# A change to a kernel

A Trainium2 kernel in raw Bass. Each change is traced through the code before it is run; then its result is given, and at the end why.

## The inputs

The reference program's inputs, by name, type and shape:

~~~text
L0_attn_x: float32 [2, 1024, 128]
L0_attn_Wq: float32 [6, 128, 128]
L0_attn_bq: float32 [6, 128]
L0_attn_Wk: float32 [6, 128, 128]
L0_attn_bk: float32 [6, 128]
L0_attn_Wv: float32 [6, 128, 128]
L0_attn_bv: float32 [6, 128]
L0_attn_Wo: float32 [6, 128, 128]
L0_attn_bo: float32 [6, 128]
L0_attn_W1: float32 [6, 128, 512]
L0_attn_b1: float32 [6, 512]
L0_attn_W2: float32 [6, 512, 128]
L0_attn_b2: float32 [6, 128]
L0_attn_ln1_g: float32 [6, 128]
L0_attn_ln1_b: float32 [6, 128]
L0_attn_ln2_g: float32 [6, 128]
L0_attn_ln2_b: float32 [6, 128]
L0_attn_lnf_g: float32 [128]
L0_attn_lnf_b: float32 [128]
L0_ffn_kernel: float32 [128, 128]
L0_ffn_bias: float32 [128]
L0_ffn_a: float32 [128, 16]
L0_ffn_b: float32 [16, 128]
~~~

## The kernel

This version passes the check below. Parts that the changes do not touch are left out, as marked.

~~~python
from contextlib import ExitStack
from itertools import groupby
import concourse.bass as bass
from concourse import mybir
F32 = mybir.dt.float32
F16 = mybir.dt.float16
BF16 = mybir.dt.bfloat16
ALU = mybir.AluOpType
ACT = mybir.ActivationFunctionType
AX_X = mybir.AxisListType.X
P = 128
L, B, T, D, HID, NH = 6, 2, 1024, 128, 512, 16
HD = D // NH
SETS = 4
AHEAD = 8
BUFS = 6
G = 32
BANK = 512
TILES = B * T // P
TB = T // P
HC = HID // P
KROWS = 101
MSCALE = 256.0
SCALE = float(HD) ** -0.5
# ... lines 25 to 31 left out
    plan, at = [], 0
# ... lines 33 to 36 left out
PLAN = plan_chunks()
CHUNKS = PLAN[-1][0] + 1
# ... lines 39 to 46 left out
    for free, run in groupby([not (f >> i) & 1 for i in range(bits - 1, -1, -1)] + [True] * 5):
# ... lines 48 to 52 left out
def packed(ap, f, bits):
    runs = [len(list(run)) for free, run in
            groupby([not (f >> i) & 1 for i in range(bits - 1, -1, -1)] + [True] * 5) if free]
    names = "abcdefgh"[:len(runs)]
    return ap.rearrange(f"p ({' '.join(names)}) -> p {' '.join(names)}",
# ... lines 58 to 79 stand in the diff
    places = {}
    if cur:
        free = [-1] * AHEAD + [i for i in range(END_AT) if tail or FLOW[i][0] != "f1"]
        for n, x in enumerate((u, c) for u in (1, 2, 3) for c in range(CHUNKS)):
# ... lines 84 to 89 left out
def products():
    places = {}
    for s in range(SETS):
        for c in range(CHUNKS):
# ... lines 94 to 97 left out
                i = max(i, last)
            places[s, c] = last = i
    return places
# ... lines 101 to 145 stand in the diff
    with ExitStack() as ctx:
        def sb(name, shape, dt=F32):
            return ctx.enter_context(nc.sbuf_tensor(name, shape, dt))
# ... lines 149 to 153 left out
        s2 = psum("s2", [P, 2, BANK])
        sums = psum("sums", [P, T])
        work = psum("work", [P, 2, BANK])
# ... lines 157 to 159 left out
        ht = sb("ht", [P, B * T])
        ysub = sb("ysub", [P, T])
        ylast = sb("ylast", [P, 1])
        csum = sb("csum", [P, T])
        q_hl = sb("q_hl", [P, 2, T], F16)
        k_hl = sb("k_hl", [P, 2, T], F16)
# ... lines 166 to 173 left out
        mxe = sb("mxe", [P, TB, SETS, 4, HD], F16)
        probs = sb("probs", [P, BUFS, BANK])
        plo = sb("plo", [P, BUFS, BANK], BF16)
        em = sb("em", [P, T])
        num = sb("num", [P, B, T])
        den = sb("den", [P, B, T])
        hid = sb("hid", [P, HC, T])
        qkv_sb = sb("qkv_sb", [P, 2, 3, D])
        acols_sb = sb("acols_sb", [P, 2, 2])
        wo_sb = sb("wo_sb", [P, D])
        w1_sb = sb("w1_sb", [P, HID])
        w2_sb = sb("w2_sb", [P, HC, D])
        tcols_sb = sb("tcols_sb", [P, 9])
        rows_sb = sb("rows_sb", [P, 6, D])
        lnf_sb = sb("lnf_sb", [P, 2, D])
        stats = sb("stats", [P, TB, 6])
# ... lines 190 to 195 stand in the diff
        masks_sb = sb("masks_sb", [P, 4 + 32 + 32])
        kext = sb("kext", [P, P], F16)
        nm = sb("nm", [P, T])
# ... lines 199 to 209 left out
        bv_col = tcols_sb[:, 0:1]
# ... lines 211 to 218 left out
        attn_w = (sem("attn_w0"), sem("attn_w1"))
        names = ["tail_w", "work_full", "work_free0", "work_free1", "hi_cast", "lo_cast",
                 "q_in0", "q_in1", "q_in2", "q_in3", "k_in0", "k_in1", "k_in2", "k_in3",
# ... lines 222 to 234 stand in the diff
            def __init__(self, cur, tail, nxt):
                self.order = work_order(cur is not None, tail is not None, nxt is not None)
            def bank(self, key):
                return work[:, self.order.index(key) % 2, :]
            def claim(self, eng, key):
                i = self.order.index(key)
                if i >= 2:
                    eng.wait_ge(work_free[i % 2], i // 2)
            def filled(self, eng, key):
                eng.wait_ge(work_full, self.order.index(key) + 1)
            def free(self, key):
                return work_free[self.order.index(key) % 2]
# ... lines 247 to 249 left out
        def phases(eng, run):
            def end(n):
                eng.sem_inc(phase_in, 1)
                eng.wait_ge(phase_out, n)
                eng.sem_inc(phase_begun, 1)
# ... lines 255 to 300 left out
            eng.wait_ge(pre, NPRE[step])
        def prev(eng, step):
            if NPRE[step] > 1:
# ... lines 304 to 310 stand in the diff
            return src[:, :, :, i, :], place
        block = ctx.enter_context(nc.Block())
        @block.sync
        def _(sp):
            for dst, src in ((fw_sb[:], fw), (fa_sb[:], fa), (fb_sb[0:16, :], fb), (ident_sb[:], ident),
# ... lines 316 to 321 left out
                sp.dma_start(dst, src).then_inc(consts_in, 16)
# ... lines 323 to 325 left out
            def attn_weights(b, l):
                one = bass.ds(l, 1)
                for i, src in enumerate((wq, wk, wv)):
                    sp.dma_start(qkv_sb[:, b, i, :], src[one, :, :].rearrange("a p n -> (a p) n")).then_inc(attn_w[b], 16)
                sp.dma_start(acols_sb[:, b, :], acols[one, :, :].rearrange("a p n -> (a p) n")).then_inc(attn_w[b], 16)
# ... lines 331 to 377 left out
        def _(pe):
            def transposes(b, g, dst):
                for i in range(4):
                    last = pe.transpose(dst[:, i * P:(i + 1) * P], xn[:, 4 * g + i, :], ident_sb[:])
                return last
# ... lines 383 to 391 left out
            def half_ffn(which, b):
                for g in range(2):
                    prev(pe, f"{which}{b}_t{g}")
                    transposes(b, g, work[:, g, :]).then_inc(pre, 1)
                for g in range(2):
                    prev(pe, f"{which}{b}_f{g}")
                    for i in range(4):
                        mm = pe.matmul(work[:, g, i * P:(i + 1) * P],
                                       ht[:, (b * TB + 4 * g + i) * P:][:, 0:P], weff[:],
                                       start=True, stop=True)
                    mm.then_inc(pre, 1)
            for b in range(B):
                half_ffn("in", b)
                for g in range(2):
                    prev(pe, f"ln{b}_t{g}")
                    transposes(b, g, work[:, g, :]).then_inc(pre, 1)
            def run(cur, tb, nxt, nl):
                W = Work(cur, tb, nxt)
                first = first_units(cur, nxt)
# ... lines 411 to 433 stand in the diff
                        rhs = q[:, q0:q0 + n] if f == 0 else queries(q, f, 5)
                        o = dst[:, at:at + n] if f == 0 else packed(dst[:, at:at + n], f, 5)
                        mm = pe.matmul(o, ks[0:nrows, u, f, :, :].rearrange("p s j -> p (s j)"), rhs,
                                       start=True, stop=True)
                    mm.then_inc(ready, 1)
                def first_pass(u, c):
                    n = first.index(u) * CHUNKS + c
                    if c == 0 and u != 1:
                        pe.wait_ge(q_in[u], 48)
                        pe.wait_ge(stack_ready, stack.index(u) + 1)
# ... lines 444 to 446 left out
                def second_pass(u, c):
# ... lines 448 to 450 left out
                    if n >= 2:
                        pe.wait_ge(p_ready, n - 1)
                    scores(u, c, s2[:, c % 2, :], P, s2_ready)
                def weigh(u, c):
# ... lines 455 to 461 left out
                    for k, weights in enumerate((high, plo[:, n % BUFS, :])):
                        for at, f, q0, cnt in in_chunk(c):
# ... lines 464 to 470 left out
                            for g in range(halves):
                                part = pr[:, g * (cnt // halves):(g + 1) * (cnt // halves)]
                                mm = pe.matmul(queries(sums[0:96, g * BANK:(g + 1) * BANK], f & 15, 4), lhs,
                                               packed(part, f & 15, 4), start=False, stop=True,
                                               skip_group_check=True)
                    mm.then_inc(pv_done, 1)
                def turn_max(u):
                    W.claim(pe, ("turn", u))
                    pe.wait_ge(max_step, (first.index(u) + 1) * NMAX)
                    o = W.bank(("turn", u)).bitcast(BF16)
                    for t in range(TB):
                        mm = pe.transpose(o[:, t * P:(t + 1) * P], mrun[:, u % 2, t * P:(t + 1) * P], ident_b[:])
                    mm.then_inc(work_full, 1)
                def extras(u):
                    pe.wait_ge(mx_ready, first.index(u) + 1)
                    W.claim(pe, ("e", u))
                    o = W.bank(("e", u))
                    for t in range(TB):
                        r = slice(96, P) if t < 4 else slice(64, 96)
# ... lines 490 to 542 stand in the diff
                for i, place in enumerate(FLOW):
                    if cur is not None and place[0] in range(SETS):
                        second_pass(*place)
                    for u, c in passes[i]:
                        first_pass(u, c)
# ... lines 548 to 576 stand in the diff
            after(pe, "consts")
            phases(pe, run)
# ... lines 579 to 581 left out
        def _(act):
            def run(cur, tb, nxt, nl):
# ... lines 584 to 597 stand in the diff
                    act.wait_ge(s1_ready, n + 1)
                    if c < 2:
                        dst = mrun[:, u % 2, c * BANK:(c + 1) * BANK]
                    else:
# ... lines 602 to 604 left out
                        dst = sc[:, k % 3, 0:used]
                    act.copy(dst, s1[:, c % 2, 0:used]).then_inc(s1_free, 1)
                def exp_scores(u, c):
# ... lines 608 to 612 left out
                    act.activation(probs[:, n % BUFS, 0:used], s2[:, c % 2, 0:used], ACT.Exp,
                                   scale=SCALE).then_inc(p_ready, 1)
                def take_sums(u):
                    act.wait_ge(pv_done, (u + 1) * CHUNKS)
                    r = slice(32 * u, 32 * u + 32)
                    act.copy(num[r, cur, :], sums[32:64, :]).then_inc(pv_evac, 1)
                    act.copy(den[r, cur, :], sums[64:96, :]).then_inc(pv_evac, 1)
                def extras(u):
                    W.filled(act, ("e", u))
                    n = first.index(u)
                    act.copy(qs[96:P, u, 0:BANK], W.bank(("e", u))[96:P, :])
# ... lines 624 to 638 stand in the diff
                    act.activation(hid[:, c, g * BANK:(g + 1) * BANK], W.bank(("f1", i)), ACT.Gelu,
# ... lines 640 to 657 stand in the diff
                    act.copy(place(0), src).then_inc(vb_hi, 1)
                passes = passes_at(cur, tb, nxt)
                for u, c in passes[-1]:
                    copy_scores(u, c)
                for i, place in enumerate(FLOW):
# ... lines 663 to 667 left out
                        copy_scores(u, c)
                    if cur is not None:
# ... lines 670 to 690 stand in the diff
                    act.wait_ge(pv_evac, 2 * SETS)
                    for g in range(2):
# ... lines 693 to 696 left out
        def _(pool):
            steps = [0]
            def done(ins):
                steps[0] += 1
# ... lines 701 to 706 stand in the diff
                pool.tensor_tensor(rstd[:], rstd[:], mhalf[:], ALU.pow).then_inc(out_sem, 1)
            def outer_rsqrt(name):
# ... lines 709 to 714 left out
            def run(cur, tb, nxt, nl):
                steps[0] = 0
                def split_weights(u, c):
                    n = u * CHUNKS + c
                    pool.wait_ge(pv_done, n - BUFS + 1)
                    pool.wait_ge(p_ready, n + 1)
                    used = sum(x[-1] for x in in_chunk(c))
                    w = probs[:, n % BUFS, 0:used]
                    high = w.bitcast(BF16).rearrange("p (n two) -> p n two", two=2)[:, :, 1]
                    pool.tensor_tensor(plo[:, n % BUFS, 0:used], w, high, ALU.subtract).then_inc(lo_pool, 1)
                def finish_attention():
# ... lines 726 to 732 stand in the diff
                        done(pool.tensor_tensor(rows_sb[:, 3, :], rows_sb[:, 3, :], rows_sb[:, 1, :], ALU.add))
                    hb = h[:, tb * TB:(tb + 1) * TB, :]
                    done(pool.tensor_tensor(hb, hb, rows_sb[:, 0:1, :].to_broadcast([P, TB, D]), ALU.add))
                    pool.sem_inc(h_ready, 1)
                def norm(k):
                    pool.wait_ge(mv_ready, k + 1)
                    rsqrt(lambda: None, rstd_ready, None)
                def affine(k):
                    hb = h[:, tb * TB:(tb + 1) * TB, :]
                    pool.wait_ge(xn_ready, k + 1)
                    done(pool.tensor_tensor(hb, xn[:], rows_sb[:, 2 + 2 * k:3 + 2 * k, :].to_broadcast([P, TB, D]), ALU.mult))
                    done(pool.tensor_tensor(hb, hb, rows_sb[:, 3 + 2 * k:4 + 2 * k, :].to_broadcast([P, TB, D]), ALU.add))
                    pool.sem_inc(h_ready, 1)
                def subset_sums(bit):
                    src = ht[:, cur * T:(cur + 1) * T] if bit == 0 else ysub[:]
                    vs = src.rearrange("p (a two c) -> p a two c", two=2, c=1 << bit)
                    vy = ysub[:].rearrange("p (a two c) -> p a two c", two=2, c=1 << bit)
                    if bit == 0:
                        pool.tensor_copy(vy[:, :, 0, :], vs[:, :, 0, :])
                    done(pool.tensor_tensor(vy[:, :, 1, :], vs[:, :, 1, :], vs[:, :, 0, :], ALU.add))
                def complements():
                    done(pool.tensor_copy(ylast[:], ysub[:, T - 1:T]))
                    pool.tensor_scalar(ysub[:], ysub[:], -1.0, ylast[:], ALU.mult, ALU.add).then_inc(y_ready, 1)
# ... lines 756 to 784 stand in the diff
            for b in range(B):
                outer_rsqrt(f"fin{b}")
# ... lines 787 to 789 left out
        def _(dve):
            steps = [0]
            def done(ins):
                steps[0] += 1
                ins.then_inc(dve_step, 1)
                dve.wait_ge(dve_step, steps[0])
            def tile_stats(b):
                for t in range(TB):
                    ins = dve.bn_stats(stats[:, t, :], h[:, b * TB + t, :])
                done(ins)
                for t in range(TB):
                    ins = dve.bn_aggr(mv[:, t, :], stats[:, t, :])
                return ins
# ... lines 803 to 832 left out
            def turned(name, b):
                for g in range(2):
                    after(dve, f"{name}_t{g}")
                    dve.tensor_copy(ht[:, b * T + g * BANK:][:, 0:BANK], work[:, g, :]).then_inc(pre, 1)
# ... lines 837 to 867 left out
            dve.sem_inc(pre, 1)
            dve.sem_clear(dve_step)
            def run(cur, tb, nxt, nl):
                W = Work(cur, tb, nxt)
                first = first_units(cur, nxt)
# ... lines 873 to 888 stand in the diff
                        ins = dve.tensor_scalar(ks[0:96, u, :, i, :],
                                                kst[0:96, u % 2, :].rearrange("p (g j) -> p g j", g=G),
                                                head_of_row[0:96, i:i + 1], None, ALU.mult)
                    ins.then_inc(stack_ready, 1)
                def running_max(u, c):
                    dve.wait_ge(s1_free, first.index(u) * CHUNKS + c + 1)
                    k = first.index(u) * (CHUNKS - 2) + c - 2
                    n = max_steps(k - 1) if k else 0
                    for at, f, q0, cnt in in_chunk(c):
# ... lines 898 to 900 left out
                        dve.tensor_tensor(m, packed(sc[:, k % 3, at:at + cnt], f, 5), m, ALU.max).then_inc(max_step, 1)
                        n += 1
                def split_weights(u, c):
                    n = u * CHUNKS + c
                    if n >= BUFS:
                        dve.wait_ge(pv_done, n - BUFS + 1)
                    dve.wait_ge(p_ready, n + 1)
                    used = sum(x[-1] for x in in_chunk(c))
                    w = probs[:, n % BUFS, 0:used]
                    high = w.bitcast(BF16).rearrange("p (n two) -> p n two", two=2)[:, :, 1]
                    dve.tensor_tensor(plo[:, n % BUFS, 0:used], w, high, ALU.subtract).then_inc(lo_dve, 1)
                def add_sums(u):
                    dve.wait_ge(pv_evac, 2 * u + 1)
                    r = slice(32 * u, 32 * u + 32)
                    dve.tensor_tensor(num[r, cur, :], sums[0:32, :], num[r, cur, :], ALU.add).then_inc(num_sum, 1)
                def row_max(u):
                    W.filled(dve, ("turn", u))
                    done(dve.tensor_reduce(mt[:], W.bank(("turn", u)).bitcast(BF16).rearrange("p (th j) -> p th j", j=32),
                                           AX_X, ALU.max))
                    dve.sem_inc(W.free(("turn", u)), 1)
                    v = mx[:, :, 5:9]
                    done(dve.scalar_tensor_tensor(v, mt[:].rearrange("p (t h) -> p t h", h=4), -1.0 / MSCALE,
                                                  floor_q.rearrange("p (t h) -> p t h", h=4), ALU.mult, ALU.min))
                    dve.tensor_copy(mxe[:, :, u, :, :], v.unsqueeze(3).to_broadcast([P, TB, 4, HD])).then_inc(mx_ready, 1)
                def ratio(c):
                    if c == 0:
                        dve.wait_ge(em_min, 1)
# ... lines 928 to 952 stand in the diff
                def low_values(j):
# ... lines 954 to 963 stand in the diff
                for i, place in enumerate(FLOW):
                    if cur is not None and place[0] in range(SETS) and not by_pool(*place):
                        split_weights(*place)
                    for u, c in passes[i]:
                        if c >= 2:
                            running_max(u, c)
                    for u in first:
                        if i == row_at[u]:
                            row_max(u)
                    if cur is not None:
                        for u in range(SETS):
# ... lines 975 to 1001 stand in the diff
                hb = h[:, b * TB:(b + 1) * TB, :]
                prev(dve, f"fin{b}_mv")
# ... lines 1004 to 1006 left out
                dve.tensor_tensor(hb, xn[:], lnf_sb[:, 1:2, :].to_broadcast([P, TB, D]), ALU.add).then_inc(pre, 1)
                after(dve, f"fin{b}_h")
                dve.tensor_tensor(hb, hb, x1[:, b * TB:(b + 1) * TB, :], ALU.add).then_inc(pre, 1)
# ... lines 1010 to 1063 left out
~~~

## The check

Each version is built for the chip and then run in the instruction-level simulator with its race detector on. The run must end, and the outputs must be finite and agree with the reference within bounds. A version can fail by a data race, a semaphore race, a deadlock, NaN or inf, wrong values, a read of memory that it has not written, or a refusal by the build. The simulator fills memory that was never written with NaN and refuses most reads of bytes that still belong to an earlier tile. The race detector takes semaphore waits and drains, with what follows from them, as order. Queue order serves between TensorE's matmuls and transposes, except in the row-tile case below; on another engine it does not order a compute instruction's write after an earlier compute instruction's read, whatever the distance. It also counts as data races, when nothing orders them, two engines on one PSUM bank and 32-partition quadrant, reads included; two matmuls from different row tiles of one tiling mode into one bank and quadrant; and two Pool instructions in which different Q7 cores both read or both write the same 16 partitions, the cores being counted from each operand's start partition. A wait on an engine's compute instruction covers its earlier compute instructions. Most reads of SBUF or PSUM bytes last written under another tensor's name are refused, padding included.

## Change 1, to the kernel above

~~~diff
--- before.py
+++ after.py
@@ -58,22 +58,21 @@
                         **{k: 1 << n for k, n in zip(names, runs)})
 LAG = 2
 EVAC = 4
-FLOW = [(s, c) for s in (0, 1) for c in range(CHUNKS)]
-MLP_AT = len(FLOW)
-FLOW += [("f1", i) for i in range(2 * HC)]
-FLOW += [(s, c) for s in (2, 3) for c in range(CHUNKS)]
+FLOW = [(s, c) for s in range(SETS) for c in range(CHUNKS)]
+MLP_AT = FLOW.index((1, 5))
+FLOW[MLP_AT:MLP_AT] = [("f1", i) for i in range(2 * HC)]
 END_AT = len(FLOW)
 FLOW += [("end", i) for i in range(CHUNKS + 8)]
-AT_RATIO, AT_OUTPUT, AT_STATS_1 = (0, 2), (0, 14), (1, 0)
-AT_NORM_1, AT_TURN_1 = (1, 3), (1, 6)
-AT_MLP_2, AT_STATS_2, AT_NORM_2, AT_TURN_2 = (2, 6), (2, 8), (2, 10), (2, 13)
-AT_EM, AT_MASKED, AT_PROJECT = (2, 15), (3, 1), (3, 1)
-AT_SPREAD = {2: (0, 5), 3: (1, 5), 0: (3, 6), 1: ("end", 0)}
-START_0 = (3, 8)
+AT_RATIO, AT_BIAS, AT_OUTPUT, AT_STATS_1 = (0, 1), (0, 8), (0, 10), (0, 11)
+AT_NORM_1, AT_TURN_1 = (0, 15), (1, 2)
+AT_MLP_2, AT_STATS_2, AT_NORM_2, AT_TURN_2 = (1, 6), (1, 14), (2, 1), (2, 4)
+AT_EM, AT_MASKED, AT_PROJECT = (2, 14), (3, 0), (2, 6)
+START_0 = (2, 14)
+AT_BITS = [(0, 6), (0, 7), (0, 8), (0, 9), (1, 0), (1, 2), (1, 3), (1, 5), (1, 9), (1, 11), (1, 12)]
 VALUES_AT = 2
 TURN_LAG = 2
 ROW_LAG, EXTRA_LAG = 2, 4
-POOL_LO = (4, 9, 14)
+POOL_LO = (2, 6, 10, 14)
 def at(place):
     return FLOW.index(place)
 def first_passes(cur, tail, nxt):
@@ -101,45 +100,46 @@
 def value_moves(i):
     j = 2 * (i - END_AT - VALUES_AT)
     return (j, j + 1) if 0 <= j < CHUNKS else ()
-def turn_place(first, u):
-    place = first[u, CHUNKS - 1] + TURN_LAG
-    return max(place, END_AT + VALUES_AT + CHUNKS // 2 + 1) if u == 0 else place
 def work_uses(cur, tail, nxt):
     uses = [[] for _ in FLOW]
     first = first_passes(cur, tail, nxt)
     if tail:
-        uses[at(AT_OUTPUT)].append("o")
-        uses[at(AT_TURN_1)].append("t1")
+        for i in range(TB):
+            uses[at(AT_OUTPUT) + i // 4].append(("o", i))
+            uses[at(AT_MLP_2) + i].append(("f2", i))
+        for g in range(2):
+            uses[at(AT_TURN_1) + g].append(("t1", g))
+            uses[at(AT_TURN_2) + g].append(("t2", g))
         for i in range(2 * HC):
-            uses[MLP_AT + i].append("f1")
-        uses[at(AT_MLP_2)].append("f2")
-        uses[at(AT_TURN_2)].append("t2")
+            uses[MLP_AT + i].append(("f1", i))
     for u in ([1, 2, 3] if cur else []) + ([0] if nxt else []):
-        turn = turn_place(first, u)
-        uses[turn].append(("turn", u))
-        uses[turn + EXTRA_LAG].append(("e", u))
-    if cur:
-        uses[at(AT_EM)].append("em")
-        uses[at(AT_MASKED)].append("c")
-    if nxt:
-        uses[at(AT_PROJECT)].append("q")
-        uses[at(AT_PROJECT)].append("k")
-        uses[END_AT].append("v")
+        uses[first[u, CHUNKS - 1] + TURN_LAG].append(("turn", u))
+        uses[first[u, CHUNKS - 1] + TURN_LAG + EXTRA_LAG].append(("e", u))
+    for g in range(2):
+        if cur:
+            uses[at(AT_EM) + g].append(("em", g))
+            uses[at(AT_MASKED) + g].append(("c", g))
+        if nxt:
+            uses[at(AT_PROJECT) + g].append(("q", g))
+            uses[at(AT_PROJECT) + 2 + g].append(("k", g))
     return uses
+def spread_places(first):
+    places = {u: first[u, 0] - 2 for u in (2, 3, 0) if (u, 0) in first}
+    if 0 in places:
+        places[1] = first[0, 0] + 4
+    return places
 def by_pool(s, c):
     return s > 0 and c in POOL_LO
 def lo_count(s, c, pool):
     return sum(by_pool(i, j) == pool for i in range(s + 1) for j in range(CHUNKS) if (i, j) <= (s, c))
 def work_order(cur, tail, nxt):
     order = []
-    for i, place in enumerate(work_uses(cur, tail, nxt)):
-        for use in place:
-            if isinstance(use, tuple):
-                order.append(use)
-            elif use == "f1":
-                order.append((use, i - MLP_AT))
-            else:
-                order += [(use, 0), (use, 1)]
+    for place in work_uses(cur, tail, nxt):
+        for kind, i in place:
+            if kind not in ("o", "f2"):
+                order.append((kind, i))
+            elif i % 4 == 0:
+                order.append((kind, i // 4))
     return order
 def build(nc, x, wq, wk, wv, wo, w1, w2, acols, tcols, rows, lnf, fw, fbias, fa, fb,
           ident, masks, kextra, qextra, qrows, pos, nmask, out):
@@ -190,6 +190,7 @@
         mv = sb("mv", [P, TB, 2])
         rstd = sb("rstd", [P, TB])
         mhalf = sb("mhalf", [P, TB])
+        mone = sb("mone", [P, 1])
         ident_sb = sb("ident_sb", [P, P])
         ident_h = sb("ident_h", [P, P], F16)
         ident_b = sb("ident_b", [P, P], BF16)
@@ -222,13 +223,13 @@
                  "stack_ready", "s1_ready", "s1_free", "max_step", "mx_ready", "ext_done",
                  "s2_ready", "p_ready", "lo_dve", "lo_pool", "pv_done", "pv_evac", "num_sum", "vb_hi", "vb_lo",
                  "y_ready", "dve_step", "pool_step", "em_min", "den_ready", "att_ready", "xn_ready",
-                 "rstd_ready", "mv_ready", "ht_ready", "h_ready", "hid_ready"]
+                 "rstd_ready", "mv_ready", "ht_ready", "h_ready", "hid_ready", "ratio_ready", "v_ready"]
         S = {n: sem(n) for n in names}
         (tail_w, work_full, work_free0, work_free1, hi_cast, lo_cast, q_in0, q_in1, q_in2, q_in3,
          k_in0, k_in1, k_in2, k_in3, stack_ready, s1_ready, s1_free, max_step, mx_ready, ext_done, s2_ready,
          p_ready, lo_dve, lo_pool, pv_done, pv_evac, num_sum, vb_hi, vb_lo, y_ready, dve_step, pool_step,
          em_min, den_ready, att_ready, xn_ready, rstd_ready, mv_ready, ht_ready, h_ready,
-         hid_ready) = (S[n] for n in names)
+         hid_ready, ratio_ready, v_ready) = (S[n] for n in names)
         work_free = (work_free0, work_free1)
         q_in, k_in = (q_in0, q_in1, q_in2, q_in3), (k_in0, k_in1, k_in2, k_in3)
         class Work:
@@ -304,7 +305,7 @@
                 eng.wait_ge(pre, NPRE[step] - 1)
         def value_block(j):
             a, i = divmod(j, 4)
-            src = work[32 * a:32 * a + 32, :, :].rearrange("p g (t s i d) -> p (g t) s i d", t=4, s=SETS, i=4)
+            src = s2[32 * a:32 * a + 32, :, :].rearrange("p g (t s i d) -> p (g t) s i d", t=4, s=SETS, i=4)
             def place(part):
                 c = 32 * part + HD * i
                 return vb[32 * i:32 * i + 32, :, :, c:c + HD].rearrange("p s (t a) d -> p t a s d", a=4)[:, :, a, :, :]
@@ -411,23 +412,21 @@
                 stack = stacks(cur, nxt)
                 passes = passes_at(cur, tb, nxt)
                 uses = work_uses(cur is not None, tb is not None, nxt is not None)
-                def project():
-                    pe.wait_ge(attn_w[nxt], 64 * nl + 64)
-                    if tb is not None:
-                        pe.wait_ge(ht_ready, 4)
-                    for i, kind in enumerate("qk"):
-                        for g in range(2):
-                            W.claim(pe, (kind, g))
-                            pe.matmul(W.bank((kind, g)), qkv_sb[:, nxt, i, :], ht[:, nxt * T + g * BANK:][:, 0:BANK],
-                                      start=True, stop=True).then_inc(work_full, 1)
+                def project(i, kind, g):
+                    if i == 0 and g == 0:
+                        pe.wait_ge(attn_w[nxt], 64 * nl + 64)
+                        if tb is not None:
+                            pe.wait_ge(ht_ready, 4)
+                    W.claim(pe, (kind, g))
+                    pe.matmul(W.bank((kind, g)), qkv_sb[:, nxt, i, :], ht[:, nxt * T + g * BANK:][:, 0:BANK],
+                              start=True, stop=True).then_inc(work_full, 1)
                 def values():
-                    for g in range(2):
-                        W.claim(pe, ("v", g))
-                        for i in range(4):
-                            mm = pe.matmul(W.bank(("v", g))[:, i * P:(i + 1) * P],
-                                           ht[:, nxt * T + (4 * g + i) * P:][:, 0:P], qkv_sb[:, nxt, 2, :],
-                                           start=True, stop=True)
-                        mm.then_inc(work_full, 1)
+                    if cur is not None:
+                        pe.wait_ge(p_ready, SETS * CHUNKS)
+                    for t in range(TB):
+                        mm = pe.matmul(s2[:, t // 4, (t % 4) * P:(t % 4 + 1) * P], ht[:, nxt * T + t * P:][:, 0:P],
+                                       qkv_sb[:, nxt, 2, :], start=True, stop=True)
+                    mm.then_inc(v_ready, 1)
                 def scores(u, c, dst, nrows, ready):
                     for at, f, q0, n in in_chunk(c):
                         q = qs[0:nrows, u, :]
@@ -490,53 +489,50 @@
                         mm = pe.matmul(o[r, (t % 4) * P:(t % 4 + 1) * P], mx[:, t, :], ident_h[:],
                                        start=True, stop=True)
                     mm.then_inc(work_full, 1)
-                def max_rows():
-                    for g in range(2):
-                        W.claim(pe, ("em", g))
-                        for i in range(4):
-                            t = 4 * g + i
-                            mm = pe.matmul(W.bank(("em", g))[:, i * P:(i + 1) * P],
-                                           mxe[:, t, :, :, :].rearrange("p s h d -> p (s h d)"), ident_h[:],
-                                           start=True, stop=True)
+                def max_rows(g):
+                    W.claim(pe, ("em", g))
+                    for i in range(4):
+                        t = 4 * g + i
+                        mm = pe.matmul(W.bank(("em", g))[:, i * P:(i + 1) * P],
+                                       mxe[:, t, :, :, :].rearrange("p s h d -> p (s h d)"), ident_h[:],
+                                       start=True, stop=True)
+                    mm.then_inc(work_full, 1)
+                def masked_sums(g):
+                    pe.wait_ge(y_ready, 1)
+                    W.claim(pe, ("c", g))
+                    pe.matmul(W.bank(("c", g)), qkv_sb[:, cur, 2, :], ysub[:, g * BANK:(g + 1) * BANK],
+                              start=True, stop=True).then_inc(work_full, 1)
+                def output(t):
+                    g, i = divmod(t, 4)
+                    if t == 0:
+                        if tb == 0:
+                            pe.wait_ge(tail_w, 80)
+                        pe.wait_ge(att_ready, 1)
+                    if i == 0:
+                        W.claim(pe, ("o", g))
+                    mm = pe.matmul(W.bank(("o", g))[:, i * P:(i + 1) * P], num[:, tb, t * P:(t + 1) * P], wo_sb[:],
+                                   start=True, stop=True)
+                    if i == 3:
                         mm.then_inc(work_full, 1)
-                def masked_sums():
-                    pe.wait_ge(y_ready, 1)
-                    for g in range(2):
-                        W.claim(pe, ("c", g))
-                        pe.matmul(W.bank(("c", g)), qkv_sb[:, cur, 2, :], ysub[:, g * BANK:(g + 1) * BANK],
-                                  start=True, stop=True).then_inc(work_full, 1)
-                def output():
-                    if tb == 0:
-                        pe.wait_ge(tail_w, 80)
-                    pe.wait_ge(att_ready, 1)
-                    for g in range(2):
-                        W.claim(pe, ("o", g))
-                        for i in range(4):
-                            mm = pe.matmul(W.bank(("o", g))[:, i * P:(i + 1) * P],
-                                           num[:, tb, (4 * g + i) * P:(4 * g + i + 1) * P], wo_sb[:],
-                                           start=True, stop=True)
-                        mm.then_inc(work_full, 1)
-                def turn(k):
+                def turn(k, g):
                     pe.wait_ge(xn_ready, k)
-                    for g in range(2):
-                        W.claim(pe, (f"t{k}", g))
-                        transposes(tb, g, W.bank((f"t{k}", g))).then_inc(work_full, 1)
+                    W.claim(pe, (f"t{k}", g))
+                    transposes(tb, g, W.bank((f"t{k}", g))).then_inc(work_full, 1)
                 def mlp_1(i):
                     g, c = divmod(i, HC)
                     pe.wait_ge(ht_ready, g + 1)
                     W.claim(pe, ("f1", i))
                     pe.matmul(W.bank(("f1", i)), w1_sb[:, c * P:(c + 1) * P],
                               ht[:, tb * T + g * BANK:][:, 0:BANK], start=True, stop=True).then_inc(work_full, 1)
-                def mlp_2():
-                    for g in range(2):
-                        pe.wait_ge(hid_ready, HC * (g + 1))
+                def mlp_2(t):
+                    g, i = divmod(t, 4)
+                    pe.wait_ge(hid_ready, HC * (g + 1))
+                    if i == 0:
                         W.claim(pe, ("f2", g))
-                        for i in range(4):
-                            t = 4 * g + i
-                            for c in range(HC):
-                                mm = pe.matmul(W.bank(("f2", g))[:, i * P:(i + 1) * P],
-                                               hid[:, c, t * P:(t + 1) * P], w2_sb[:, c, :],
-                                               start=(c == 0), stop=(c == HC - 1))
+                    for c in range(HC):
+                        mm = pe.matmul(W.bank(("f2", g))[:, i * P:(i + 1) * P], hid[:, c, t * P:(t + 1) * P],
+                                       w2_sb[:, c, :], start=(c == 0), stop=(c == HC - 1))
+                    if i == 3:
                         mm.then_inc(work_full, 1)
                 for u, c in passes[-1]:
                     first_pass(u, c)
@@ -548,29 +544,31 @@
                     if cur is not None:
                         for u, c in weigh_at[i]:
                             weigh(u, c)
-                    for use in uses[i]:
-                        if use in [("turn", u) for u in first]:
-                            turn_max(use[1])
-                        if use in [("e", u) for u in first]:
-                            extras(use[1])
+                    for use, k in uses[i]:
+                        if use == "turn":
+                            turn_max(k)
+                        if use == "e":
+                            extras(k)
                         if use == "em":
-                            max_rows()
+                            max_rows(k)
                         if use == "c":
-                            masked_sums()
+                            masked_sums(k)
                         if use == "o":
-                            output()
+                            output(k)
                         if use == "t1":
-                            turn(1)
+                            turn(1, k)
                         if use == "f1":
-                            mlp_1(i - MLP_AT)
+                            mlp_1(k)
                         if use == "f2":
-                            mlp_2()
+                            mlp_2(k)
                         if use == "t2":
-                            turn(2)
+                            turn(2, k)
                         if use == "q":
-                            project()
-                        if use == "v":
-                            values()
+                            project(0, "q", k)
+                        if use == "k":
+                            project(1, "k", k)
+                    if nxt is not None and i == END_AT:
+                        values()
                 if nxt is not None:
                     pe.wait_ge(q_in[1], 48)
                     pe.wait_ge(stack_ready, len(stack))
@@ -584,14 +582,13 @@
                 W = Work(cur, tb, nxt)
                 first = first_units(cur, nxt)
                 lasts = first_passes(cur is not None, tb is not None, nxt is not None)
-                e_at = {u: turn_place(lasts, u) + EXTRA_LAG for u in first}
-                def cast_hi():
-                    act.wait_ge(attn_w[nxt], 64 * nl + 64)
-                    for i, (kind, dst) in enumerate((("q", q_hl), ("k", k_hl))):
-                        for g in range(2):
-                            W.filled(act, (kind, g))
-                            act.activation(dst[:, 0, g * BANK:(g + 1) * BANK], W.bank((kind, g)), ACT.Identity,
-                                           bias=acols_sb[:, nxt, i:i + 1], scale=1.0).then_inc(hi_cast, 1)
+                e_at = {u: lasts[u, CHUNKS - 1] + TURN_LAG + EXTRA_LAG for u in first}
+                def cast_hi(i, kind, dst, g):
+                    if i == 0 and g == 0:
+                        act.wait_ge(attn_w[nxt], 64 * nl + 64)
+                    W.filled(act, (kind, g))
+                    act.activation(dst[:, 0, g * BANK:(g + 1) * BANK], W.bank((kind, g)), ACT.Identity,
+                                   bias=acols_sb[:, nxt, i:i + 1], scale=1.0).then_inc(hi_cast, 1)
                 def copy_scores(u, c):
                     n = first.index(u) * CHUNKS + c
                     used = sum(x[-1] for x in in_chunk(c))
@@ -624,15 +621,20 @@
                     act.copy(qs[96:P, u, BANK:T], W.bank(("e", u))[64:96, :]).then_inc(ext_done, 1)
                     act.wait_ge(ext_done, n + 1)
                     act.sem_inc(W.free(("e", u)), 1)
-                def turned(k):
-                    for g in range(2):
-                        key = (f"t{k}", g)
-                        W.filled(act, key)
-                        act.activation(ht[:, tb * T + g * BANK:][:, 0:BANK], W.bank(key), ACT.Identity,
-                                       bias=tcols_sb[:, 2 * k + 4:2 * k + 5],
-                                       scale=tcols_sb[:, 2 * k + 3:2 * k + 4]).then_inc(ht_ready, 1)
-                        act.wait_ge(ht_ready, 2 * k - 1 + g)
-                        act.sem_inc(W.free(key), 1)
+                def turned(k, g):
+                    key = (f"t{k}", g)
+                    W.filled(act, key)
+                    act.activation(ht[:, tb * T + g * BANK:][:, 0:BANK], W.bank(key), ACT.Identity,
+                                   bias=tcols_sb[:, 2 * k + 4:2 * k + 5],
+                                   scale=tcols_sb[:, 2 * k + 3:2 * k + 4]).then_inc(ht_ready, 1)
+                    act.wait_ge(ht_ready, 2 * k - 1 + g)
+                    act.sem_inc(W.free(key), 1)
+                def value_bias():
+                    act.wait_ge(ratio_ready, 1)
+                    if tb == 0:
+                        act.wait_ge(tail_w, 80)
+                    act.activation(num[:, tb, :], num[:, tb, :], ACT.Identity, bias=bv_col,
+                                   scale=1.0).then_inc(att_ready, 1)
                 def gelu(i):
                     g, c = divmod(i, HC)
                     W.filled(act, ("f1", i))
@@ -640,18 +642,16 @@
                                    bias=tcols_sb[:, 1 + c:2 + c], scale=1.0).then_inc(hid_ready, 1)
                     act.wait_ge(hid_ready, i + 1)
                     act.sem_inc(W.free(("f1", i)), 1)
-                def masked_weights():
-                    for g in range(2):
-                        W.filled(act, ("em", g))
-                        act.activation(em[:, g * BANK:(g + 1) * BANK], W.bank(("em", g)), ACT.Exp,
-                                       scale=SCALE * MSCALE).then_inc(W.free(("em", g)), 1)
-                def masked_sums():
-                    for g in range(2):
-                        W.filled(act, ("c", g))
-                        act.copy(csum[:, g * BANK:(g + 1) * BANK], W.bank(("c", g))).then_inc(W.free(("c", g)), 1)
+                def masked_weights(g):
+                    W.filled(act, ("em", g))
+                    act.activation(em[:, g * BANK:(g + 1) * BANK], W.bank(("em", g)), ACT.Exp,
+                                   scale=SCALE * MSCALE).then_inc(W.free(("em", g)), 1)
+                def masked_sums(g):
+                    W.filled(act, ("c", g))
+                    act.copy(csum[:, g * BANK:(g + 1) * BANK], W.bank(("c", g))).then_inc(W.free(("c", g)), 1)
                 def place_values(j):
                     if j == 0:
-                        W.filled(act, ("v", 1))
+                        act.wait_ge(v_ready, 1)
                         if cur is not None:
                             act.wait_ge(pv_done, SETS * CHUNKS)
                     src, place = value_block(j)
@@ -670,21 +670,25 @@
                         for u in range(SETS):
                             if i == weigh_places[u, CHUNKS - 1] + 1:
                                 take_sums(u)
-                        if place == AT_EM:
-                            masked_weights()
-                        if place == AT_MASKED:
-                            masked_sums()
+                        if i - at(AT_EM) in (0, 1):
+                            masked_weights(i - at(AT_EM))
+                        if i - at(AT_MASKED) in (0, 1):
+                            masked_sums(i - at(AT_MASKED))
                     for u in first:
                         if i == e_at[u] + 1:
                             extras(u)
                     if tb is not None:
-                        if place == AT_TURN_1:
-                            turned(1)
-                        if place == AT_TURN_2:
-                            turned(2)
+                        if place == AT_BIAS:
+                            value_bias()
+                        if i - at(AT_TURN_1) in (0, 1):
+                            turned(1, i - at(AT_TURN_1))
+                        if i - at(AT_TURN_2) in (0, 1):
+                            turned(2, i - at(AT_TURN_2))
                     if nxt is not None:
-                        if place == AT_PROJECT:
-                            cast_hi()
+                        if i - at(AT_PROJECT) in (0, 1):
+                            cast_hi(0, "q", q_hl, i - at(AT_PROJECT))
+                        if i - at(AT_PROJECT) in (2, 3):
+                            cast_hi(1, "k", k_hl, i - at(AT_PROJECT) - 2)
                         for j in value_moves(i):
                             place_values(j)
                 if cur is not None:
@@ -701,6 +705,7 @@
                 ins.then_inc(pool_step, 1)
                 pool.wait_ge(pool_step, steps[0])
             pool.memset(mhalf[:], -0.5)
+            pool.memset(mone[:], -1.0)
             def rsqrt(src_ready, out_sem, wait_val):
                 src_ready()
                 done(pool.tensor_scalar(rstd[:], mv[:, :, 1], EPS, None, ALU.add))
@@ -726,7 +731,8 @@
                     done(pool.tensor_scalar(em[:], em[:], 1.0, None, ALU.min))
                     pool.sem_inc(em_min, 1)
                     done(pool.tensor_tensor(hid[:, 0, :], em[:], nm[:], ALU.mult))
-                    pool.tensor_tensor(den[:, tb, :], den[:, tb, :], hid[:, 0, :], ALU.add).then_inc(den_ready, 1)
+                    done(pool.tensor_tensor(den[:, tb, :], den[:, tb, :], hid[:, 0, :], ALU.add))
+                    pool.tensor_tensor(den[:, tb, :], den[:, tb, :], mone[:].to_broadcast([P, T]), ALU.pow).then_inc(den_ready, 1)
                 def residual_bias():
                     if tb == 0:
                         pool.wait_ge(tail_w, 80)
@@ -756,29 +762,23 @@
                 if tb is not None:
                     finish_attention()
                     residual_bias()
-                if cur is not None:
-                    for bit in range(4):
-                        subset_sums(bit)
-                if tb is not None:
-                    norm(0)
-                for s in range(1, SETS):
-                    for i, c in enumerate(POOL_LO):
-                        if cur is not None:
-                            split_weights(s, c)
-                            if s == 1 and i < 2:
-                                subset_sums(4 + 2 * i)
-                                subset_sums(5 + 2 * i)
-                            if s == 2 and i < 2:
-                                subset_sums(8 + i)
-                            if s == 2 and i == 2:
-                                complements()
-                        if tb is not None:
-                            if (s, i) == (1, 2):
-                                affine(0)
-                            if (s, i) == (2, 0):
-                                norm(1)
-                            if (s, i) == (3, 0):
-                                affine(1)
+                for i, place in enumerate(FLOW):
+                    if cur is not None:
+                        if place[0] in range(SETS) and by_pool(*place):
+                            split_weights(*place)
+                        if place in AT_BITS[:-1]:
+                            subset_sums(AT_BITS.index(place))
+                        if place == AT_BITS[-1]:
+                            complements()
+                    if tb is not None:
+                        if i == at(AT_STATS_1) + 1:
+                            norm(0)
+                        if place == AT_NORM_1:
+                            affine(0)
+                        if i == at(AT_STATS_2) + 1:
+                            norm(1)
+                        if place == AT_NORM_2:
+                            affine(1)
             after(pool, "consts")
             phases(pool, run)
             steps[0] = 0
@@ -873,16 +873,16 @@
                 steps[0] = 0
                 passes = passes_at(cur, tb, nxt)
                 lasts = first_passes(cur is not None, tb is not None, nxt is not None)
-                row_at = {u: turn_place(lasts, u) + ROW_LAG for u in first}
-                def cast_lo():
-                    for i, (kind, dst) in enumerate((("q", q_hl), ("k", k_hl))):
-                        for g in range(2):
-                            c = slice(g * BANK, (g + 1) * BANK)
-                            dve.wait_ge(hi_cast, 2 * i + g + 1)
-                            dve.scalar_tensor_tensor(dst[:, 1, c], W.bank((kind, g)), acols_sb[:, nxt, i:i + 1],
-                                                     dst[:, 0, c], ALU.add, ALU.subtract).then_inc(lo_cast, 1)
-                            dve.wait_ge(lo_cast, 2 * i + g + 1)
-                            dve.sem_inc(W.free((kind, g)), 1)
+                row_at = {u: lasts[u, CHUNKS - 1] + TURN_LAG + ROW_LAG for u in first}
+                def cast_lo(n, kind, dst, g):
+                    if n == 0:
+                        dve.wait_ge(attn_w[nxt], 64 * nl + 64)
+                    c = slice(g * BANK, (g + 1) * BANK)
+                    dve.wait_ge(hi_cast, n + 1)
+                    dve.scalar_tensor_tensor(dst[:, 1, c], W.bank((kind, g)), acols_sb[:, nxt, n // 2:n // 2 + 1],
+                                             dst[:, 0, c], ALU.add, ALU.subtract).then_inc(lo_cast, 1)
+                    dve.wait_ge(lo_cast, n + 1)
+                    dve.sem_inc(W.free((kind, g)), 1)
                 def spread_keys(u):
                     dve.wait_ge(k_in[u], 48)
                     for i in range(SETS):
@@ -928,25 +928,18 @@
                         done(dve.tensor_tensor(csum[:], csum[:], em[:, ::-1], ALU.mult))
                     if c == 1:
                         done(dve.tensor_tensor(num[:, tb, :], num[:, tb, :], csum[:, ::-1], ALU.add))
-                    if 3 <= c < 7:
+                    if c == 6:
                         dve.wait_ge(den_ready, 1)
-                        q = slice((c - 3) * T // 4, (c - 2) * T // 4)
-                        done(dve.reciprocal(den[:, tb, q], den[:, tb, q]))
-                    if c == 7:
-                        done(dve.tensor_tensor(num[:, tb, :], num[:, tb, :], den[:, tb, :], ALU.mult))
-                    if c == 8:
-                        if tb == 0:
-                            dve.wait_ge(tail_w, 80)
-                        dve.tensor_scalar(num[:, tb, :], num[:, tb, :], bv_col, None, ALU.add).then_inc(att_ready, 1)
-                def add_stats(k):
+                        dve.tensor_tensor(num[:, tb, :], num[:, tb, :], den[:, tb, :], ALU.mult).then_inc(ratio_ready, 1)
+                def add_product(k, g):
                     dve.wait_ge(h_ready, k + 1)
-                    for g in range(2):
-                        key = (("o", "f2")[k], g)
-                        W.filled(dve, key)
-                        hg = h[:, tb * TB + 4 * g:tb * TB + 4 * g + 4, :].rearrange("p t d -> p (t d)")
-                        done(dve.tensor_tensor(hg, W.bank(key), hg, ALU.add))
-                        dve.sem_inc(W.free(key), 1)
-                    tile_stats(tb).then_inc(mv_ready, 1)
+                    key = (("o", "f2")[k], g)
+                    W.filled(dve, key)
+                    hg = h[:, tb * TB + 4 * g:tb * TB + 4 * g + 4, :].rearrange("p t d -> p (t d)")
+                    done(dve.tensor_tensor(hg, W.bank(key), hg, ALU.add))
+                    dve.sem_inc(W.free(key), 1)
+                    if g == 1:
+                        tile_stats(tb).then_inc(mv_ready, 1)
                 def norm(k):
                     dve.wait_ge(rstd_ready, k + 1)
                     normalize(h[:, tb * TB:(tb + 1) * TB, :]).then_inc(xn_ready, 1)
@@ -954,10 +947,6 @@
                     src, place = value_block(j)
                     dve.wait_ge(vb_hi, 4 * (j // 4) + 4)
                     dve.tensor_tensor(place(1), src, place(0), ALU.subtract).then_inc(vb_lo, 1)
-                    if j == CHUNKS - 1:
-                        dve.wait_ge(vb_lo, CHUNKS)
-                        for g in range(2):
-                            dve.sem_inc(W.free(("v", g)), 1)
                 for u, c in passes[-1]:
                     if c >= 2:
                         running_max(u, c)
@@ -975,27 +964,31 @@
                             if i == weigh_places[u, CHUNKS - 1] + 2:
                                 add_sums(u)
                     for u in stacks(cur, nxt):
-                        if place == AT_SPREAD[u]:
+                        if i == spread_places(lasts)[u]:
                             spread_keys(u)
                     if tb is not None:
                         if i < CHUNKS:
                             ratio(i - at(AT_RATIO))
-                        if place == AT_STATS_1:
-                            add_stats(0)
+                        if i - at(AT_STATS_1) in (0, 1):
+                            add_product(0, i - at(AT_STATS_1))
                         if place == AT_NORM_1:
                             norm(0)
+                        if i == at(AT_MLP_2) + 4:
+                            add_product(1, 0)
                         if place == AT_STATS_2:
-                            add_stats(1)
+                            add_product(1, 1)
                         if place == AT_NORM_2:
                             norm(1)
                     if nxt is not None:
-                        if place == AT_PROJECT:
-                            dve.wait_ge(attn_w[nxt], 64 * nl + 64)
-                            cast_lo()
+                        n = i - at(AT_PROJECT)
+                        if n in range(4):
+                            cast_lo(n, "qk"[n // 2], (q_hl, k_hl)[n // 2], n % 2)
                         for j in value_moves(i):
                             low_values(j)
                 if cur is not None:
                     dve.wait_ge(num_sum, SETS)
+                if nxt is not None:
+                    dve.wait_ge(vb_lo, CHUNKS)
             phases(dve, run)
             steps[0] = 0
             for b in range(B):
~~~

### Trace

1. The hunks in order.
- Constants: FLOW now puts the eight f1 places inside set 1, before (1,5). The AT_ places that stay, START_0 and POOL_LO move, AT_BIAS and AT_BITS are new, and AT_SPREAD is dropped.
- `work_uses`, `work_order`: one use per half or tile. "v" leaves `work`, and turn_place is dropped. `spread_places` is new.
- Buffers and semaphores: `mone` [P,1]; `ratio_ready` and `v_ready`.
- `value_block`: source is `s2` instead of `work`.
- PE: project, max_rows, masked_sums, output, turn and mlp_2 are split by half or tile; `values` writes `s2`.
- ACT: cast_hi, turned and masked_* are split; `value_bias` on `num` is new.
- Pool: den gets `pow` with `mone`; its work follows FLOW.
- DVE: cast_lo is split, the reciprocal is removed, add_stats becomes add_product, and there is a final wait on `vb_lo`.

2. FLOW in numbers. `value_moves` uses j < CHUNKS and `divmod(j, 4)` selects four quadrants, so CHUNKS is 16. (0,c) is 0–15, (1,0..4) is 16–20, f1 is 21–28, (1,5..15) is 29–39, set 2 is 40–55, set 3 is 56–71, and END_AT is 72. With a tail, `free` is eight times -1 and then every index. The line assigning it is left out; one pass per entry fits the old spread places 5 and 21. Then (1,8) is at 0, (1,15) at 7, (2,0) at 8, (2,15) at 23, (3,0) at 24, (3,3) at 27 and (3,15) at 39.

3. Values in `s2`. Could PE overwrite scores still being read? `pe.wait_ge(p_ready, SETS * CHUNKS)` means all 64 exps have completed, and they are the readers of `s2`. ACT starts on `v_ready` 1. DVE waits `vb_hi` 4, 8, 12, 16, so it reads quadrant a while ACT is on a later one; the PSUM page measures different quadrants of one bank as clean. `dve.wait_ge(vb_lo, CHUNKS)` holds the end of the run until the last reader has finished.

4. `mone` and the reciprocal. The memset is on Pool, and the pow follows `done(... den add ...)`, whose wait covers earlier Pool instructions, the memset included. All operands are SBUF and start at partition 0. DVE waits `den_ready` 1 before the multiply at index 7 (AT_RATIO 1, c = 6); c = 1 was closed by `done`.

5. `value_bias`. ACT at 8 waits `ratio_ready`, and `tail_w` 80 when tb is 0, then increments `att_ready`. PE output at 10 waits `att_ready` 1. Every writer of `num` is ordered here.

6. Pool order. Bits 0–9 are at 6, 7, 8, 9, 16, 18, 19, 29, 33, 35, and complements at 36: ten bits, then one complement. Each bit ends in `done`. norm(0) at 12 needs mv_ready from DVE at 12 and PE output at 11. affine(0) at 15 needs xn_ready from DVE at 15, which needs norm(0). No Pool place waits on a later Pool place. `y_ready` comes before masked_sums at 56.

7. Early project at 46–49. Could cast_hi overwrite `q_hl` or `k_hl` while loads for unit 3 read it? PE waits `q_in[3]` 48 and the stack of unit 3 before (3,0) at 24 (32 without a tail), and ACT copies those scores after `s1_ready`. So the reads are ordered before the cast.

8. Slots of `work` with cur and tail. turn 1 is at 9, e1 at 13, turn 2 at 23 + 2 = 25, and e2 at 29. The order is turn1 0, o 1 and 2, e1 3, t1 4 and 5, f1_0 to f1_4 6–10, turn2 11, f1_5 12, f1_6 13, f1_7 14, e2 15. At index 25 f1_4 precedes turn2, because `work_uses` appends f1 first. f1_6 therefore shares bank 1 with turn2.

9. Early claims. o1 at 11 waits for turn1, freed by DVE row_max(1) at 11; DVE there needs only the second and first passes of 11, which PE issues before its uses. t1_1 at 19 waits for e1, freed by ACT at 14. These close.

10. f1_6 at PE index 27. `claim` gives `eng.wait_ge(work_free[1], 6)`. The sixth free of bank 1 is slot 11, turn2. It comes from `dve.sem_inc(W.free(("turn", u)), 1)` in row_max(2), at row_at = 23 + 2 + 2 = 27. At DVE index 27 the running maxima come first: passes[27] holds (3,3), c = 3, so `dve.wait_ge(s1_free, first.index(u) * CHUNKS + c + 1)` waits for 2·16 + 4 = 36. That count is reached by ACT copy_scores(3,3), in ACT's index 27.

11. What does ACT do at index 27 before that copy? FLOW[27] is ("f1", 6). The printed ACT body after `copy_scores(u, c)` runs on without a gap to the end of the loop and holds no gelu call. So gelu is called in the five left-out lines between the loop header and `copy_scores(u, c)`, one of which is the loop over passes. Textually gelu is thus ahead of the copies. Its exact index is not printed; with f1_i consumed at its own place, gelu(6) waits `W.filled(act, ("f1", 6))` before copy_scores(3,3).

12. The cycle: ACT gelu(6) waits for PE f1_6. PE waits for DVE to free turn2. DVE waits in running_max(3,3) for s1_free 36. ACT issues that copy only after gelu(6). Could an earlier first pass provide the count? `s1_free` rises once per copy, and 36 is exactly (3,3). Could DVE reach row_max first? Its loop prints running_max ahead of row_max. In the former layout f1 stood at 32–39, while turn2 was at 25 and freed at 27, so no turn slot fell between f1 slots. Only a lag in the unseen gelu call would break the cycle.

13. Later slots. f2_0 (16) at 30 waits for f1_7; f2_1 (17) at 34 waits for e2, freed by ACT at 30. turn3 (18) at 41 waits for f2_0, freed by DVE at 34. em at 54 follows e3 in PE order, which waits for the third mx_ready, also without a tail (e3 at 53). These close.

14. Weighing. The buffer moves, the pow and the value placement are ordered. The slot sequence is not safe: turn2 placed between f1_4 and f1_5 makes f1_6 depend on DVE's place 27, which depends on ACT's copy behind gelu(6). The forecast is a hang in the first run that has both a current batch and a tail. The remaining doubt is the unprinted index of the gelu call.

Verdict before the run: it deadlocks (chance of passing: 24 in 100).

### Result

The version deadlocked.

~~~text
DeadlockException: Deadlock detected!
simulate(): machine quiescent with 14 timeline(s) still parked — deadlock:
  Core 0: PE waits for ACT, ACT waits for PE.
  The program has branches, so an instruction said to be still to come may never run.
  Core 0: PE is stuck at I-1858 (Matmult, kernel.py:525): work_free1 (Sem113) is 5 and must be >= 6. ACT I-5565 (EventSemaphore, just before kernel.py:610) adds 1 on each pass of its loop, and ACT is stuck in that loop at I-5654; 52 more instructions would add to it.
  Core 0: ACT is stuck at I-5654 (Activation, kernel.py:641): work_full (Sem111) is 13 and must be >= 14. PE I-1592 (Matmult, kernel.py:481) adds 1 on each pass of its loop, and PE is stuck in that loop at I-1858; 105 more instructions would add to it.
  Core 0: DVE is stuck at I-8542 (EventSemaphore, just before kernel.py:901): s1_free (Sem126) is 35 and must be >= 36. ACT I-5458 (TensorCopy, kernel.py:603) adds 1 on each pass of its loop, and ACT is stuck in that loop at I-5654; 175 more instructions would add to it.
  Core 0:
~~~

## Trying a fix

Steps 10 to 12 found this: PE lacks `work_free1` 6 from turn2, DVE stands at `s1_free` 35 of 36, and ACT wants `work_full` 14 for f1_6. DVE must release turn2 before `running_max(3, 3)`, so the `row_max` loop goes first.

~~~diff
--- before.py
+++ after.py
@@ -954,10 +954,10 @@
                     if cur is not None and place[0] in range(SETS) and not by_pool(*place):
                         split_weights(*place)
+                    for u in first:
+                        if i == row_at[u]:
+                            row_max(u)
                     for u, c in passes[i]:
                         if c >= 2:
                             running_max(u, c)
-                    for u in first:
-                        if i == row_at[u]:
-                            row_max(u)
                     if cur is not None:
                         for u in range(SETS):
~~~

At place 27, `row_max(2)` needs only turn2, which PE issues at 25 once `running_max(2, 15)` at 23 has counted. Its increment lets f1_6 through, then gelu(6) and the copy. Every `row_max` comes four places after its last maximum, so the swap adds no wait on a later event, and `mt`, `mx` and `mxe` are not touched by `running_max`. What remains is a race or wrong value that the hang hid, perhaps in left-out lines. Chance of passing: 77 in 100.

The patched version passed the check.

The run confirms that the swap ends the hang and that no hidden fault stops this check; the patched version was not run on a chip. The patch cures the fault and keeps the whole change. Maxima of a place now queue behind its `row_max`.

## Why change 1 failed

The rule comes from the code: `claim` waits for the free of the slot two earlier, so what the freeing engine issues before that free may not need a result held behind the claim. Before the change the same DVE order was harmless, because no turn slot lay between f1 slots.

On a chip (not run) the waits are equally unsatisfiable; the Trainium skill's hang page lists such waits as a cause.

The trace in hindsight. The forecast was right, and by the real cause: steps 8 and 10 to 12 decided it, and they hold.

Step 11 rested on five left-out lines for the place at which `gelu` is called. The failing run bears its reading out: ACT was parked at the Gelu activation while the copy count was still one short. Step 2 rested on the left-out assignment of first passes, and the place of (3,3) that follows from it agrees with the message. The try rests on the same left-out lines, and on those inside `running_max` for its claim that `mt`, `mx` and `mxe` are not touched there.

The patched version passed, which agrees with the closings in steps 3 to 7, 9 and 13 as far as this check reaches; the failing run alone did not prove them.

To carry over. When places in a schedule that shares rotating PSUM slots are moved, recompute the slot order and, for each claim, follow the engine that frees the bank's previous slot. Check that what that engine issues before the free does not need a result held behind the claim.
